# Splitting the first image's skip-connection update between GpSimd and VectorE, with the shared completion counters rebased

A Trainium2 kernel in raw Bass, reviewed for correctness before it was run.

## The reference

~~~python
import numpy as np
import jax
import jax.numpy as jnp
def _softmax(x, axis=-1):
    return jax.nn.softmax(x, axis=axis)
def _gelu(x):
    return jax.nn.gelu(x, approximate=True)
def _silu(x):
    return jax.nn.silu(x)
def _sigmoid(x):
    return jax.nn.sigmoid(x)
def _layernorm(x, axis=-1, eps=1e-05):
    m = jnp.mean(x, axis=axis, keepdims=True)
    v = jnp.var(x, axis=axis, keepdims=True)
    return (x - m) / jnp.sqrt(v + eps)
def _scatter_add(tgt, idx, src, axis=0):
    return tgt.at[idx].add(src)
def _segment_sum(src, seg, n):
    return jax.ops.segment_sum(src, seg, n)
kernel_name = 'mk_conv_seq_d2_conv_nhwc256_r2_77eefb'
def setup_inputs(seed: int=0):
    np.random.seed(seed)
    _w = jnp.asarray
    def _rec_inputs():
        import jax
        import jax.numpy as jnp
        _gk = jax.random.key(seed)
        x = -0.000125 + 0.9999 * jax.random.normal(jax.random.fold_in(_gk, 1), (2, 128, 128, 128), jnp.float32)
        return x
    x = _rec_inputs()
    def _L0_conv_setup():
        import jax, jax.numpy as jnp
        import numpy as np
        EPS = 1e-05
        LAM = 0.01
        NUM_BLOCKS = 8
        def layer_norm(x, g, b):
            mu = jnp.mean(x, axis=-1, keepdims=True)
            var = jnp.mean(jnp.square(x - mu), axis=-1, keepdims=True)
            return (x - mu) * jax.lax.rsqrt(var + EPS) * g + b
        def softshrink(v, lam):
            return jnp.where(jnp.abs(v) > lam, v - jnp.sign(v) * lam, jnp.zeros_like(v))
        def afno_filter(x, w1, b1, w2, b2):
            B, H, W, C = x.shape
            bs = C // NUM_BLOCKS
            xf = jnp.fft.rfft2(x, axes=(1, 2), norm='ortho')
            xf = xf.reshape(B, H, W // 2 + 1, NUM_BLOCKS, bs)
            xr, xi = (jnp.real(xf), jnp.imag(xf))
            o1r = jax.nn.relu(jnp.einsum('bhwni,nio->bhwno', xr, w1[0]) - jnp.einsum('bhwni,nio->bhwno', xi, w1[1]) + b1[0])
            o1i = jax.nn.relu(jnp.einsum('bhwni,nio->bhwno', xi, w1[0]) + jnp.einsum('bhwni,nio->bhwno', xr, w1[1]) + b1[1])
            o2r = jnp.einsum('bhwni,nio->bhwno', o1r, w2[0]) - jnp.einsum('bhwni,nio->bhwno', o1i, w2[1]) + b2[0]
            o2i = jnp.einsum('bhwni,nio->bhwno', o1i, w2[0]) + jnp.einsum('bhwni,nio->bhwno', o1r, w2[1]) + b2[1]
            o2r = softshrink(o2r, LAM)
            o2i = softshrink(o2i, LAM)
            yf = (o2r + 1j * o2i).reshape(B, H, W // 2 + 1, C)
            y = jnp.fft.irfft2(yf, s=(H, W), axes=(1, 2), norm='ortho')
            return y + x
        key = jax.random.key(seed)
        ks = jax.random.split(key, 16)
        B, H, W, C = (2, 128, 128, 128)
        bs = C // NUM_BLOCKS
        latent = 4 * C
        scale = 0.02
        return {'x': jax.random.normal(ks[0], (B, H, W, C), dtype=jnp.float32), 'n1_g': jnp.ones((C,), jnp.float32), 'n1_b': jnp.zeros((C,), jnp.float32), 'n2_g': jnp.ones((C,), jnp.float32), 'n2_b': jnp.zeros((C,), jnp.float32), 'w1': scale * jax.random.normal(ks[1], (2, NUM_BLOCKS, bs, bs), jnp.float32), 'b1': scale * jax.random.normal(ks[2], (2, NUM_BLOCKS, bs), jnp.float32), 'w2': scale * jax.random.normal(ks[3], (2, NUM_BLOCKS, bs, bs), jnp.float32), 'b2': scale * jax.random.normal(ks[4], (2, NUM_BLOCKS, bs), jnp.float32), 'mw1': jax.random.normal(ks[5], (C, latent), jnp.float32) / np.sqrt(C), 'mb1': jnp.zeros((latent,), jnp.float32), 'mw2': jax.random.normal(ks[6], (latent, C), jnp.float32) / np.sqrt(latent), 'mb2': jnp.zeros((C,), jnp.float32)}
    _L0_conv_all = _L0_conv_setup()
    _L0_conv_in = {k: v for k, v in _L0_conv_all.items() if k in ('n1_g', 'n1_b', 'n2_g', 'n2_b', 'w1', 'b1', 'w2', 'b2', 'mw1', 'mb1', 'mw2', 'mb2')}
    del _L0_conv_all
    def _L1_conv_setup():
        import jax, jax.numpy as jnp
        import numpy as np
        EPS = 1e-05
        LAM = 0.01
        NUM_BLOCKS = 8
        def layer_norm(x, g, b):
            mu = jnp.mean(x, axis=-1, keepdims=True)
            var = jnp.mean(jnp.square(x - mu), axis=-1, keepdims=True)
            return (x - mu) * jax.lax.rsqrt(var + EPS) * g + b
        def softshrink(v, lam):
            return jnp.where(jnp.abs(v) > lam, v - jnp.sign(v) * lam, jnp.zeros_like(v))
        def afno_filter(x, w1, b1, w2, b2):
            B, H, W, C = x.shape
            bs = C // NUM_BLOCKS
            xf = jnp.fft.rfft2(x, axes=(1, 2), norm='ortho')
            xf = xf.reshape(B, H, W // 2 + 1, NUM_BLOCKS, bs)
            xr, xi = (jnp.real(xf), jnp.imag(xf))
            o1r = jax.nn.relu(jnp.einsum('bhwni,nio->bhwno', xr, w1[0]) - jnp.einsum('bhwni,nio->bhwno', xi, w1[1]) + b1[0])
            o1i = jax.nn.relu(jnp.einsum('bhwni,nio->bhwno', xi, w1[0]) + jnp.einsum('bhwni,nio->bhwno', xr, w1[1]) + b1[1])
            o2r = jnp.einsum('bhwni,nio->bhwno', o1r, w2[0]) - jnp.einsum('bhwni,nio->bhwno', o1i, w2[1]) + b2[0]
            o2i = jnp.einsum('bhwni,nio->bhwno', o1i, w2[0]) + jnp.einsum('bhwni,nio->bhwno', o1r, w2[1]) + b2[1]
            o2r = softshrink(o2r, LAM)
            o2i = softshrink(o2i, LAM)
            yf = (o2r + 1j * o2i).reshape(B, H, W // 2 + 1, C)
            y = jnp.fft.irfft2(yf, s=(H, W), axes=(1, 2), norm='ortho')
            return y + x
        key = jax.random.key(seed)
        ks = jax.random.split(key, 16)
        B, H, W, C = (2, 128, 128, 128)
        bs = C // NUM_BLOCKS
        latent = 4 * C
        scale = 0.02
        return {'x': jax.random.normal(ks[0], (B, H, W, C), dtype=jnp.float32), 'n1_g': jnp.ones((C,), jnp.float32), 'n1_b': jnp.zeros((C,), jnp.float32), 'n2_g': jnp.ones((C,), jnp.float32), 'n2_b': jnp.zeros((C,), jnp.float32), 'w1': scale * jax.random.normal(ks[1], (2, NUM_BLOCKS, bs, bs), jnp.float32), 'b1': scale * jax.random.normal(ks[2], (2, NUM_BLOCKS, bs), jnp.float32), 'w2': scale * jax.random.normal(ks[3], (2, NUM_BLOCKS, bs, bs), jnp.float32), 'b2': scale * jax.random.normal(ks[4], (2, NUM_BLOCKS, bs), jnp.float32), 'mw1': jax.random.normal(ks[5], (C, latent), jnp.float32) / np.sqrt(C), 'mb1': jnp.zeros((latent,), jnp.float32), 'mw2': jax.random.normal(ks[6], (latent, C), jnp.float32) / np.sqrt(latent), 'mb2': jnp.zeros((C,), jnp.float32)}
    _L1_conv_all = _L1_conv_setup()
    _L1_conv_in = {k: v for k, v in _L1_conv_all.items() if k in ('n1_g', 'n1_b', 'n2_g', 'n2_b', 'w1', 'b1', 'w2', 'b2', 'mw1', 'mb1', 'mw2', 'mb2')}
    del _L1_conv_all
    return {'x': x, 'L0_conv_n1_g': _L0_conv_in['n1_g'], 'L0_conv_n1_b': _L0_conv_in['n1_b'], 'L0_conv_n2_g': _L0_conv_in['n2_g'], 'L0_conv_n2_b': _L0_conv_in['n2_b'], 'L0_conv_w1': _L0_conv_in['w1'], 'L0_conv_b1': _L0_conv_in['b1'], 'L0_conv_w2': _L0_conv_in['w2'], 'L0_conv_b2': _L0_conv_in['b2'], 'L0_conv_mw1': _L0_conv_in['mw1'], 'L0_conv_mb1': _L0_conv_in['mb1'], 'L0_conv_mw2': _L0_conv_in['mw2'], 'L0_conv_mb2': _L0_conv_in['mb2'], 'L1_conv_n1_g': _L1_conv_in['n1_g'], 'L1_conv_n1_b': _L1_conv_in['n1_b'], 'L1_conv_n2_g': _L1_conv_in['n2_g'], 'L1_conv_n2_b': _L1_conv_in['n2_b'], 'L1_conv_w1': _L1_conv_in['w1'], 'L1_conv_b1': _L1_conv_in['b1'], 'L1_conv_w2': _L1_conv_in['w2'], 'L1_conv_b2': _L1_conv_in['b2'], 'L1_conv_mw1': _L1_conv_in['mw1'], 'L1_conv_mb1': _L1_conv_in['mb1'], 'L1_conv_mw2': _L1_conv_in['mw2'], 'L1_conv_mb2': _L1_conv_in['mb2']}
def reference(x, L0_conv_n1_g, L0_conv_n1_b, L0_conv_n2_g, L0_conv_n2_b, L0_conv_w1, L0_conv_b1, L0_conv_w2, L0_conv_b2, L0_conv_mw1, L0_conv_mb1, L0_conv_mw2, L0_conv_mb2, L1_conv_n1_g, L1_conv_n1_b, L1_conv_n2_g, L1_conv_n2_b, L1_conv_w1, L1_conv_b1, L1_conv_w2, L1_conv_b2, L1_conv_mw1, L1_conv_mb1, L1_conv_mw2, L1_conv_mb2):
    import jax
    import jax.numpy as jnp
    def _L0_conv_ref(x, n1_g, n1_b, n2_g, n2_b, w1, b1, w2, b2, mw1, mb1, mw2, mb2):
        import jax, jax.numpy as jnp
        import numpy as np
        EPS = 1e-05
        LAM = 0.01
        NUM_BLOCKS = 8
        def layer_norm(x, g, b):
            mu = jnp.mean(x, axis=-1, keepdims=True)
            var = jnp.mean(jnp.square(x - mu), axis=-1, keepdims=True)
            return (x - mu) * jax.lax.rsqrt(var + EPS) * g + b
        def softshrink(v, lam):
            return jnp.where(jnp.abs(v) > lam, v - jnp.sign(v) * lam, jnp.zeros_like(v))
        def afno_filter(x, w1, b1, w2, b2):
            B, H, W, C = x.shape
            bs = C // NUM_BLOCKS
            xf = jnp.fft.rfft2(x, axes=(1, 2), norm='ortho')
            xf = xf.reshape(B, H, W // 2 + 1, NUM_BLOCKS, bs)
            xr, xi = (jnp.real(xf), jnp.imag(xf))
            o1r = jax.nn.relu(jnp.einsum('bhwni,nio->bhwno', xr, w1[0]) - jnp.einsum('bhwni,nio->bhwno', xi, w1[1]) + b1[0])
            o1i = jax.nn.relu(jnp.einsum('bhwni,nio->bhwno', xi, w1[0]) + jnp.einsum('bhwni,nio->bhwno', xr, w1[1]) + b1[1])
            o2r = jnp.einsum('bhwni,nio->bhwno', o1r, w2[0]) - jnp.einsum('bhwni,nio->bhwno', o1i, w2[1]) + b2[0]
            o2i = jnp.einsum('bhwni,nio->bhwno', o1i, w2[0]) + jnp.einsum('bhwni,nio->bhwno', o1r, w2[1]) + b2[1]
            o2r = softshrink(o2r, LAM)
            o2i = softshrink(o2i, LAM)
            yf = (o2r + 1j * o2i).reshape(B, H, W // 2 + 1, C)
            y = jnp.fft.irfft2(yf, s=(H, W), axes=(1, 2), norm='ortho')
            return y + x
        residual = x
        h = layer_norm(x, n1_g, n1_b)
        h = afno_filter(h, w1, b1, w2, b2)
        h = h + residual
        residual = h
        h = layer_norm(h, n2_g, n2_b)
        h = jax.nn.gelu(h @ mw1 + mb1, approximate=False)
        h = h @ mw2 + mb2
        return h + residual
    def _L1_conv_ref(x, n1_g, n1_b, n2_g, n2_b, w1, b1, w2, b2, mw1, mb1, mw2, mb2):
        import jax, jax.numpy as jnp
        import numpy as np
        EPS = 1e-05
        LAM = 0.01
        NUM_BLOCKS = 8
        def layer_norm(x, g, b):
            mu = jnp.mean(x, axis=-1, keepdims=True)
            var = jnp.mean(jnp.square(x - mu), axis=-1, keepdims=True)
            return (x - mu) * jax.lax.rsqrt(var + EPS) * g + b
        def softshrink(v, lam):
            return jnp.where(jnp.abs(v) > lam, v - jnp.sign(v) * lam, jnp.zeros_like(v))
        def afno_filter(x, w1, b1, w2, b2):
            B, H, W, C = x.shape
            bs = C // NUM_BLOCKS
            xf = jnp.fft.rfft2(x, axes=(1, 2), norm='ortho')
            xf = xf.reshape(B, H, W // 2 + 1, NUM_BLOCKS, bs)
            xr, xi = (jnp.real(xf), jnp.imag(xf))
            o1r = jax.nn.relu(jnp.einsum('bhwni,nio->bhwno', xr, w1[0]) - jnp.einsum('bhwni,nio->bhwno', xi, w1[1]) + b1[0])
            o1i = jax.nn.relu(jnp.einsum('bhwni,nio->bhwno', xi, w1[0]) + jnp.einsum('bhwni,nio->bhwno', xr, w1[1]) + b1[1])
            o2r = jnp.einsum('bhwni,nio->bhwno', o1r, w2[0]) - jnp.einsum('bhwni,nio->bhwno', o1i, w2[1]) + b2[0]
            o2i = jnp.einsum('bhwni,nio->bhwno', o1i, w2[0]) + jnp.einsum('bhwni,nio->bhwno', o1r, w2[1]) + b2[1]
            o2r = softshrink(o2r, LAM)
            o2i = softshrink(o2i, LAM)
            yf = (o2r + 1j * o2i).reshape(B, H, W // 2 + 1, C)
            y = jnp.fft.irfft2(yf, s=(H, W), axes=(1, 2), norm='ortho')
            return y + x
        residual = x
        h = layer_norm(x, n1_g, n1_b)
        h = afno_filter(h, w1, b1, w2, b2)
        h = h + residual
        residual = h
        h = layer_norm(h, n2_g, n2_b)
        h = jax.nn.gelu(h @ mw1 + mb1, approximate=False)
        h = h @ mw2 + mb2
        return h + residual
    def _gn(v, G=32, eps=1e-05):
        B_, H_, W_, C_ = v.shape
        g = v.reshape(B_, H_, W_, G, C_ // G)
        m = jnp.mean(g, axis=(1, 2, 4), keepdims=True)
        s = jnp.var(g, axis=(1, 2, 4), keepdims=True)
        return ((g - m) / jnp.sqrt(s + eps)).reshape(v.shape)
    def _ln_c(v, eps=1e-06):
        m = jnp.mean(v, axis=-1, keepdims=True)
        s = jnp.var(v, axis=-1, keepdims=True)
        return (v - m) / jnp.sqrt(s + eps)
    def _ln_t(v, eps=1e-05):
        m = jnp.mean(v, axis=-1, keepdims=True)
        s = jnp.var(v, axis=-1, keepdims=True)
        return (v - m) / jnp.sqrt(s + eps)
    def _to_tokens(v):
        B_, H_, W_, C_ = v.shape
        return v.reshape(B_, H_ * W_, C_)
    def _from_tokens(t, like):
        return t.reshape(like.shape)
    x = _L0_conv_ref(x, L0_conv_n1_g, L0_conv_n1_b, L0_conv_n2_g, L0_conv_n2_b, L0_conv_w1, L0_conv_b1, L0_conv_w2, L0_conv_b2, L0_conv_mw1, L0_conv_mb1, L0_conv_mw2, L0_conv_mb2)
    x = _L1_conv_ref(x, L1_conv_n1_g, L1_conv_n1_b, L1_conv_n2_g, L1_conv_n2_b, L1_conv_w1, L1_conv_b1, L1_conv_w2, L1_conv_b2, L1_conv_mw1, L1_conv_mb1, L1_conv_mw2, L1_conv_mb2)
    return x
_drawn_inputs = setup_inputs
def setup_inputs(seed=0):
    import zlib
    import numpy as np
    out = dict(_drawn_inputs(seed))
    spreads = {'L0_conv_n1_g': (1.0, 0.2),
     'L0_conv_n1_b': (0.0, 0.1),
     'L0_conv_n2_g': (1.0, 0.2),
     'L0_conv_n2_b': (0.0, 0.279),
     'L0_conv_mb1': (0.0, 0.267),
     'L0_conv_mb2': (0.0, 0.1),
     'L1_conv_n1_g': (1.0, 0.2),
     'L1_conv_n1_b': (0.0, 0.267),
     'L1_conv_n2_g': (1.0, 0.2),
     'L1_conv_n2_b': (0.0, 0.379),
     'L1_conv_mb1': (0.0, 0.381),
     'L1_conv_mb2': (0.0, 0.268)}
    factors = {'L0_conv_w1': 8.0,
     'L0_conv_b1': 8.0,
     'L0_conv_w2': 8.0,
     'L0_conv_b2': 6.823,
     'L1_conv_w1': 8.0,
     'L1_conv_b1': 8.0,
     'L1_conv_w2': 8.0,
     'L1_conv_b2': 8.0}
    for name, (base, spread) in spreads.items():
        noise = np.random.default_rng([zlib.crc32(name.encode()), seed]).standard_normal(out[name].shape)
        drawn = base * np.exp(spread * noise) if base else spread * noise
        out[name] = jnp.asarray(drawn.astype(out[name].dtype))
    for name, factor in factors.items():
        out[name] = (out[name] * factor).astype(out[name].dtype)
    return out
~~~

## The kernel before

This version passed the check below.

Parts that the change does not touch are left out, as marked.

~~~python
from contextlib import ExitStack
import numpy as np
import concourse.bass as bass
from concourse import mybir
F32 = mybir.dt.float32
F32R = mybir.dt.float32r
I32 = mybir.dt.int32
ALU = mybir.AluOpType
ACT = mybir.ActivationFunctionType
P = 128
IMAGES, LAYERS = 2, 2
H = W = C = 128
HALF = C // 2
BLOCK = 16
BLOCKS = HALF // BLOCK
LATENT = 4 * C
CHUNKS = LATENT // P
KWS = W // 2
ROWS = 4
TILES = H // ROWS
TOK = ROWS * W
GROUP = 4
CGROUPS = C // GROUP
BATCHES = KWS // GROUP
UNITS = 2 * BATCHES + 2
LN_EPS = 1e-5
LAM = 0.01
DC = float(np.sqrt(H * W))
MAGIC = float(0x5F3759DF - 2 ** 22 - 2 ** 30)
STEPS = [(layer, image) for layer in range(LAYERS) for image in range(IMAGES)]
LAG = 2
PRO_ACT = (7, 6, 6, 3)
CONSTS = 7 * P + 2 * BLOCKS
PAIRS = TILES // 2
EVEN = KWS + 1
PB = 8
Z_DVE0 = TILES - sum(PRO_ACT)
SPEC_IN = 16 * 4
RAW_IN = MLP_IN = 16 * 2
Y_CREDIT = 2
def row_of():
    h = np.arange(P)
    h[:HALF], h[HALF] = np.arange(1, HALF + 1), 0
    return h
def dft_constants():
    n = np.arange(P, dtype=np.float64)
    h = row_of().astype(np.float64)
    turn = 2 * np.pi / P
    scale = 1 / np.sqrt(P)
    k = np.arange(EVEN, dtype=np.float64)
    cos = np.cos(turn * np.outer(n, k)) * scale
    sin = np.sin(turn * np.outer(n, k)) * scale
# ... lines 53 to 67 left out
class Chain:
    def __init__(self, eng, sem):
        self.eng, self.sem, self.base, self.trip, self.n = eng, sem, 0, None, 0
    def add(self, ins):
        ins.then_inc(self.sem, 1)
        self.n += 1
    def settle(self):
        at = self.base + self.n
        self.eng.wait_ge(self.sem, at if self.trip is None else self.trip * self.per + at)
    def enter(self, trip, per, first):
        self.base, self.n, self.trip, self.per = self.base + self.n - first * per, 0, trip, per
# ... lines 79 to 81 left out
def afno(nc, x, consts, params, out):
    ctx = ExitStack()
    with ctx:
# ... lines 85 to 87 left out
        def size(shape):
            return int(np.prod(shape[1:])) * 4
        def sb(name, shape, dtype=F32):
            offset = top[0]
            top[0] = (offset + size(shape) + 31) // 32 * 32
            return at(name, shape, offset, dtype)
        def sem(name):
            return ctx.enter_context(nc.semaphore(name))
        resid = sb("resid", [P, H, C])
        zbuf_at = top[0]
        zbuf = sb("zbuf", [P, H, C])
        spec_at = top[0]
        spec = sb("spec", [P, KWS, 2, HALF, 2])
        spec_end = top[0]
        cst = sb("cst", [P, CONSTS])
        FW, FH, IH, DE, DO, IDENT, REVERSE = (cst[:, i * P:(i + 1) * P] for i in range(7))
        mask = cst[:, 7 * P:].rearrange("p (s b) -> p s b", s=2)
        w1s = sb("w1s", [P, 2, 2, 2, HALF])
        w2s = sb("w2s", [P, 2, 2, HALF])
        wraw = sb("wraw", [P, 2, 2, 2, BLOCK])
        vectors = sb("vectors", [P, 4, 2])
        gain64, beta64, b1v, dcbias = (vectors[:, i, :] for i in range(4))
        b2rep = sb("b2rep", [P, 2, 2, HALF])
        betarow = sb("betarow", [P, C])
        gain1 = sb("gain1", [P, C])
        columns = sb("columns", [P, 2 + CHUNKS])
        gain2, beta2, mb1 = columns[:, 0:1], columns[:, 1:2], columns[:, 2:]
        mb1f = sb("mb1f", [P, CHUNKS])
        stats = sb("stats", [P, 2, 4 * ROWS, 3])
        rstd = sb("rstd", [P, 2, 4 * ROWS])
        var = sb("var", [P, 4 * ROWS])
        shift = sb("shift", [P, 2, 2 * ROWS])
        nt0 = sb("nt0", [P, 4 * ROWS])
        xout_at = top[0]
        xout = sb("xout", [P, 2, ROWS, C])
        assert top[0] <= nc.sbuf_usable_end, (top[0], nc.sbuf_usable_end)
        mw1raw = at("mw1raw", [P, LATENT], xout_at + size([P, ROWS, C]))
        o = zbuf_at
        gsb = at("gsb", [P, 2, P, GROUP], o); o += size(gsb.shape)
        usb = at("usb", [P, 2, P, GROUP], o); o += size(usb.shape)
        osb = at("osb", [P, 2, P, GROUP], o); o += size(osb.shape)
        vsb = at("vsb", [P, 2, GROUP, 2, HALF], o); o += size(vsb.shape)
        csb = at("csb", [P, 2, GROUP, 2, HALF], o); o += size(csb.shape)
        nyq = at("nyq", [P, 2, P], o); o += size(nyq.shape)
        yedge = at("yedge", [P, 2, 2, HALF, 2], o); o += size(yedge.shape)
        tedge = at("tedge", [P, 2, 2, C], o); o += size(tedge.shape)
        assert o <= spec_at
        o = spec_at
        xnext = at("xnext", [P, 4, ROWS, C], o); o += size(xnext.shape)
# ... lines 137 to 143 left out
        mw2 = at("mw2", [P, CHUNKS, C], o); o += size(mw2.shape)
        mb2rep = at("mb2rep", [P, C], o); o += size(mb2rep.shape)
        assert o <= spec_end
        pst = at("pst", [P, TILES * ROWS, 3], o); o += size(pst.shape)
        prs = at("prs", [P, TILES * ROWS], o); o += size(prs.shape)
        pnm = at("pnm", [P, TILES * ROWS], o); o += size(pnm.shape)
        pva = at("pva", [P, PB * ROWS], o); o += size(pva.shape)
        pn0 = at("pn0", [P, PB * ROWS], o); o += size(pn0.shape)
        assert o <= spec_end
        ps = ctx.enter_context(nc.psum_tensor("ps", [P, 8, 512], F32))
        between = nc.dram_tensor("between", [IMAGES, H, W, C], F32).ap()
        cst_in, mask_in = sem("cst_in"), sem("mask_in")
        x_in = [sem(f"x_in{b}") for b in range(TILES // PB)]
        spec_in, gain_in, raw_in, mlp_in = sem("spec_in"), sem("gain_in"), sem("raw_in"), sem("mlp_in")
        spec_built, dc_mm, spec_done = sem("spec_built"), sem("dc_mm"), sem("spec_done")
        st_pro, z_dve, z_act, gz_done, r_done = (sem(n) for n in ("st_pro", "z_dve", "z_act", "gz_done", "r_done"))
        s1_mm, a_act, a_dve = (sem(n) for n in ("s1_mm", "a_act", "a_dve"))
        s2_mm, m1_mm, m2_mm = sem("s2_mm"), sem("m1_mm"), sem("m2_mm")
        g_out, e_out, u_out, o_out, v_out, y_done = sem("g_out"), sem("e_out"), sem("u_out"), sem("o_out"), sem("v_out"), sem("y_done")
        t_edge, x_mm = sem("t_edge"), sem("x_mm")
        ih_mm, v_act, v_dve = sem("ih_mm"), sem("v_act"), sem("v_dve")
        mlp_w, mlp_b_mm, mlp_b = sem("mlp_w"), sem("mlp_b_mm"), sem("mlp_b")
        iw_mm, h2_done, rs_done = sem("iw_mm"), sem("h2_done"), sem("rs_done")
        hn_done, t_mm, hi_out, lo_out = sem("hn_done"), sem("t_mm"), sem("hi_out"), sem("lo_out")
        f1_mm, gelu_out, f2_mm, y_out, x_out, mb2_done = (
            sem("f1_mm"), sem("gelu_out"), sem("f2_mm"), sem("y_out"), sem("x_out"), sem("mb2_done"))
        xn_in = [sem(f"xn_in{i}") for i in range(4)]
        x_st = [sem(f"x_st{i}") for i in range(2)]
        row0_in, row0_st = sem("row0_in"), sem("row0_st")
        dve_own = sem("dve_own")
        source = [x[0], x[1], between[0], between[1]]
        target = [between[0], between[1], out[0], out[1]]
        def tile_of(j, r):
            t = 2 * j + r // 2
            return t * -1 + (TILES - 1) if r % 2 else t
        def rows(dram, h0, n):
            return dram[bass.ds(h0, n), :, :].rearrange("h w c -> w h c")
        def transfers(sp, dram, tile, j, r, done, row0, store):
            last = isinstance(j, int) and 4 * j + r == TILES - 1
            h0 = tile_of(j, r) * ROWS + (1 if r % 2 == 0 or last else 0)
            whole = [(rows(dram, h0, ROWS - last), tile[:, 1:] if last else tile, done)]
            if last:
                whole.append((rows(dram, 0, 1), tile[:, 0:1], row0))
            for far, near, signal in whole:
                sp.dma_start(far if store else near, near if store else far).then_inc(signal, 16)
        block = ctx.enter_context(nc.Block())
        def inverse_std(dve, chain, m2, v, y, t):
            chain.add(dve.tensor_scalar(v, m2, -0.5 / C, -0.5 * LN_EPS, ALU.mult, ALU.add))
            chain.settle()
            chain.add(dve.tensor_scalar(y.bitcast(I32), v.bitcast(I32), -0.5, MAGIC, ALU.mult, ALU.add))
            for _ in range(3):
                chain.settle()
                chain.add(dve.tensor_tensor(t, y, y, ALU.mult))
                chain.settle()
# ... lines 198 to 201 left out
        def spectrum_of(n):
            return n if isinstance(n, int) and n < 2 else n - 2
        def place(c):
            return c % HALF, c // HALF
# ... lines 206 to 208 left out
        def evict_v(copy, cg, r):
            return copy(zbuf[:, :, bass.ds(GROUP * cg, GROUP)], ps[:, r].rearrange("p (i h) -> p h i", i=GROUP))
        @block.sync
        def _(sp):
            def load_spectral(layer):
                p = params[layer]
                sp.dma_start(wraw[:, :, :, :, :], p["blocks"]).then_inc(spec_in, 16)
                sp.dma_start(vectors[:, 0:3, :], p["vectors"]).then_inc(spec_in, 16)
                sp.dma_start(b2rep[:, :, :, :], p["b2"].unsqueeze(0).to_broadcast([P, 2, 2, HALF])).then_inc(spec_in, 16)
                sp.dma_start(betarow[0:1, :], p["n1_b"]).then_inc(spec_in, 16)
            def load_gain(layer):
                sp.dma_start(gain1[:, :], params[layer]["n1_g"].to_broadcast([P, C])).then_inc(gain_in, 16)
            def load_raw(layer):
                sp.dma_start(mw1raw[:, :], params[layer]["mw1"]).then_inc(raw_in, 16)
                sp.dma_start(columns[:, :], params[layer]["columns"]).then_inc(raw_in, 16)
            def load_mlp(layer):
                p = params[layer]
                sp.dma_start(mw2[:, :, :], p["mw2"].rearrange("(m k) c -> k m c", m=CHUNKS)).then_inc(mlp_in, 16)
                sp.dma_start(mb2rep[:, :], p["mb2"].to_broadcast([P, C])).then_inc(mlp_in, 16)
            n = PB * ROWS
            load_spectral(0)
            sp.dma_start(resid[:, 0:n, :], rows(source[0], 1, n)).then_inc(x_in[0], 16)
            load_gain(0)
            sp.dma_start(resid[:, n:2 * n, :], rows(source[0], n + 1, n)).then_inc(x_in[1], 16)
            sp.dma_start(resid[:, HALF, :], source[0][0]).then_inc(row0_in, 16)
            sp.dma_start(resid[:, HALF + 1:3 * n, :], rows(source[0], HALF + 1, n - 1)).then_inc(x_in[2], 16)
            sp.dma_start(resid[:, 3 * n:, :], rows(source[0], 3 * n, n)).then_inc(x_in[3], 16)
            for s, (layer, _) in enumerate(STEPS):
                last = s == len(STEPS) - 1
                sp.wait_ge(r_done, TILES * (s + 1))
                if s:
                    for i in range(2):
                        sp.wait_ge(x_st[i], 16 * (TILES // 2) * s)
                    sp.wait_ge(row0_st, 16 * s)
                load_raw(layer)
                sp.wait_ge(ih_mm, CGROUPS * (s + 1))
                load_mlp(layer)
                if not last and STEPS[s + 1][0] != layer:
                    load_gain(layer + 1)
                    load_spectral(layer + 1)
                def load(j, r):
                    sp.wait_ge(r_done, TILES * (s + 1) + 4 * j + r - 3)
                    transfers(sp, source[s + 1], xnext[:, r], j, r, xn_in[r], row0_in, False)
                def store(j, r):
                    sp.wait_ge(x_out, TILES * s + 4 * j + r + 1)
                    transfers(sp, target[s], xout[:, r % 2], j, r, x_st[r % 2], row0_st, True)
                if not last:
                    for r in range(4):
                        load(0, r)
                    with sp.Fori(1, TILES // 4 - 1) as j:
                        for r in range(4):
                            store(j - 1, r)
                            load(j, r)
                    for r in range(4):
                        store(TILES // 4 - 2, r)
                        load(TILES // 4 - 1, r)
                else:
                    with sp.Fori(0, TILES // 4 - 1) as j:
                        for r in range(4):
                            store(j, r)
                for r in range(4):
                    store(TILES // 4 - 1, r)
            for i in range(2):
                sp.wait_ge(x_st[i], 16 * (TILES // 2) * len(STEPS))
            sp.wait_ge(row0_st, 16 * len(STEPS))
        @block.tensor
        def _(pe):
# ... lines 276 to 283 left out
            def dft_w(s):
                pe.wait_ge(z_dve, Z_DVE0 + TILES * s)
                pe.wait_ge(z_act, sum(PRO_ACT))
                for cg in range(CGROUPS):
                    if cg >= 4:
                        pe.wait_ge(a_dve if cg % 2 else a_act, CGROUPS // 2 * s + (cg - 4) // 2 + 1)
                    for i in range(GROUP):
                        mm = pe.matmul(ps[:, 2 + cg % 4, P * i:P * i + P], zbuf[:, :, GROUP * cg + i], FW,
# ... lines 292 to 339 left out
            def filter_(s):
                pe.wait_ge(a_act, CGROUPS // 2 * (s + 1))
                pe.wait_ge(a_dve, CGROUPS // 2 * (s + 1))
                pe.wait_ge(y_out, Y_CREDIT + TILES * s)
                pe.wait_ge(spec_done, 1 + s // IMAGES)
# ... lines 345 to 361 left out
            def idft_h(s):
                pe.wait_ge(y_done, (UNITS + 1) * (s + 1))
                for cg in range(CGROUPS):
                    if cg >= 4:
                        pe.wait_ge(v_dve if cg % 2 else v_act, CGROUPS // 2 * s + (cg - 4) // 2 + 1)
                    for i in range(GROUP):
                        ch, q = place(GROUP * cg + i)
# ... lines 369 to 414 left out
            def mlp(s):
                pe.wait_ge(v_act, CGROUPS // 2 * (s + 1))
                pe.wait_ge(v_dve, CGROUPS // 2 * (s + 1))
                pe.wait_ge(mlp_b, s + 1)
                idft_w(s, 0)
# ... lines 420 to 453 left out
        def _(act):
            def a_out(s, q, j, r):
                act.wait_ge(s1_mm, CGROUPS * s + CGROUPS // 2 * q + 4 * j + r + 1)
                evict_a(act.copy, q, 4 * j + r, r).then_inc(a_act, 1)
            def g_copy(s, n, q, first=False):
# ... lines 459 to 476 left out
            def v_out_(s, cg, r):
                act.wait_ge(ih_mm, CGROUPS * s + cg + 1)
                evict_v(act.copy, cg, r).then_inc(v_act, 1)
            def normal(s, j, r, part):
# ... lines 481 to 485 left out
                for i in (2 * part, 2 * part + 1):
                    row = resid[:, bass.ds(ROWS * tile_of(j, r) + i, 1), :].rearrange("p h c -> p (h c)")
                    ins = act.activation(hn[:, r % 2, i, :], row, ACT.Identity,
                                         bias=shift[:, r // 2, r % 2 * ROWS + i:r % 2 * ROWS + i + 1],
# ... lines 490 to 507 left out
                    act.wait_ge(f2_mm, TILES * s + n - 1)
                act.activation(gel[:, r % 2, m, :], ps[:, 2 + m % 2], ACT.Gelu, bias=mb1f[:, m:m + 1]).then_inc(
                    gelu_out, 1)
            act.dma_start(cst[:, CONSTS - 2 * BLOCKS:], consts[:, CONSTS - 2 * BLOCKS:]).then_inc(mask_in, 16)
            act.dma_start(cst[:, :CONSTS - 2 * BLOCKS], consts[:, :CONSTS - 2 * BLOCKS]).then_inc(cst_in, 16)
            for b in range(TILES // PB):
                act.wait_ge(st_pro, b + 1)
                for t in range(PB - PRO_ACT[b], PB):
                    for i in range(ROWS):
                        h = (PB * b + t) * ROWS + i
                        ins = act.activation(zbuf[:, h, :], resid[:, h, :], ACT.Identity,
                                             bias=pnm[:, h:h + 1], scale=prs[:, h:h + 1])
                    ins.then_inc(z_act, 1)
            for s in range(len(STEPS)):
                if s:
                    act.wait_ge(r_done, TILES * (s + 1))
                for q in range(2):
                    with act.Fori(0, CGROUPS // 8) as j:
                        for r in (0, 2):
                            a_out(s, q, j, r)
                act.wait_ge(r_done, TILES * (s + 1))
                g_copy(s, 0, 0, first=True)
                g_copy(s, 1, 1, first=True)
                for q in range(2):
                    e_copy(s, q, q)
                    o_relu(s, q, q, first=True)
                for q in range(2):
                    e_copy(s, 2 + q, q, kws=1)
                    o_relu(s, 2 + q, q, kws=1)
                    if q == 0:
                        g_copy(s, 4, 0)
                def batch(b, last=False):
                    n = 2 * b + 2
                    g_copy(s, n + 1, 1)
                    e_copy(s, n, 0)
                    o_relu(s, n, 0)
# ... lines 544 to 546 left out
                    o_relu(s, n + 1, 1)
                with act.Fori(1, BATCHES - 1) as b:
                    batch(b)
                batch(BATCHES - 1, last=True)
                with act.Fori(0, CGROUPS // 4) as j:
                    for r in (0, 2):
                        v_out_(s, 4 * j + r, r)
# ... lines 554 to 587 left out
        def _(dve):
            own = Chain(dve, dve_own)
            def build_spectral(n):
                dve.wait_ge(spec_in, SPEC_IN * (n + 1))
                if n:
                    dve.wait_ge(ih_mm, CGROUPS * n * IMAGES)
                re, im = slice(0, HALF), slice(HALF, P)
                jobs = [(w1s[:, 0], wraw[:, 0], [(re, 0, 0, 0), (re, 1, 1, 0), (im, 0, 1, 1), (im, 1, 0, 0)]),
# ... lines 596 to 609 left out
                for q in range(2):
                    for kind in range(2):
                        t = w1s[:, kind, q].rearrange("p r c -> p (r c)")
                        own.add(dve.tensor_scalar(t, t, gain64[:, q:q + 1], None, ALU.mult))
                own.settle()
                dve.nop().then_inc(spec_done, 1)
            def bn(buf, row, to):
# ... lines 617 to 623 left out
            for b in range(TILES // PB):
# ... lines 625 to 627 left out
                h0 = PB * ROWS * b
                own_rows = slice(h0, h0 + PB * ROWS)
                for t in range(PB):
                    h = h0 + ROWS * t
                    own.add(bn(resid, h, pst[:, h:h + ROWS, :]))
                own.settle()
                inverse_std(dve, own, pst[:, own_rows, 2], pva[:, :], prs[:, own_rows], pn0[:, :])
                own.add(dve.scalar_tensor_tensor(pnm[:, own_rows], pst[:, own_rows, 1], -1.0, prs[:, own_rows],
                                                 ALU.mult, ALU.mult))
                own.settle()
                dve.nop().then_inc(st_pro, 1)
                for t in range(PB - PRO_ACT[b]):
                    for i in range(ROWS):
                        h = h0 + ROWS * t + i
                        ins = dve.tensor_scalar(zbuf[:, h, :], resid[:, h, :], pst[:, h, 1:2], prs[:, h:h + 1],
                                                ALU.subtract, ALU.mult)
                    ins.then_inc(z_dve, 1)
            def a_out(s, q, j, r):
                dve.wait_ge(s1_mm, CGROUPS * s + CGROUPS // 2 * q + 4 * j + r + 1)
                evict_a(dve.tensor_copy, q, 4 * j + r, r).then_inc(a_dve, 1)
            def combine(s, n, q, kws=GROUP):
                dve.wait_ge(e_out, UNITS * s + n + 1)
                odd = ps[:, 2 + q, EVEN * kws:P * kws].rearrange("p (k j) -> p k j", j=kws)
                u = usb[:, q].rearrange("p k j -> p (k j)")[:, 0:P * kws].rearrange("p (k j) -> p k j", j=kws)
                ops = (ALU.add, ALU.subtract) if kws > 1 else (ALU.subtract, ALU.add)
                dve.tensor_tensor(u[:, EVEN:], u[:, 1:KWS], odd, ops[1])
                ins = dve.tensor_tensor(u[:, 1:KWS], u[:, 1:KWS], odd, ops[0])
                ins.then_inc(u_out, 1)
            def shrink(s, n, b, q, kws=GROUP):
                dve.wait_ge(m2_mm, UNITS * s + n + 1)
                bias = b2rep[:, q].rearrange("p r c -> p (r c)").unsqueeze(1).to_broadcast([P, kws, P])
                v = vsb[:, q].rearrange("p j r c -> p j (r c)")[:, 0:kws]
                cl = csb[:, q].rearrange("p j r c -> p j (r c)")[:, 0:kws]
                src = ps[:, 4 + q, 0:P * kws].rearrange("p (j k) -> p j k", j=kws)
                dve.tensor_tensor(v, src, bias, ALU.add).then_inc(v_out, 1)
                dve.wait_ge(v_out, UNITS * s + n + 1)
                own.add(dve.tensor_scalar(cl, v, -LAM, LAM, ALU.max, ALU.min))
                own.settle()
                v, cl = vsb[:, q], csb[:, q]
                if kws == 1 or isinstance(b, int) and b == 0:
                    edge = yedge[:, 0 if kws > 1 else 1, :, :, q]
                    ins = dve.tensor_tensor(edge, v[:, 0], cl[:, 0], ALU.subtract)
                    if kws == 1:
                        ins.then_inc(y_done, 1)
                        return
                    own.add(ins)
                    dst, v, cl = spec[:, 1:GROUP, :, :, q], v[:, 1:], cl[:, 1:]
                else:
                    dst = spec[:, bass.ds(GROUP * b, GROUP), :, :, q]
                dve.tensor_tensor(dst, v, cl, ALU.subtract).then_inc(y_done, 1)
            def edges(s):
                dve.wait_ge(y_done, (UNITS + 1) * s + 4)
                own.settle()
                shift = yedge[0:1, 0, 0].rearrange("p c q -> p q c")
                own.add(dve.tensor_tensor(shift, shift, betarow[0:1, :].rearrange("p (q c) -> p q c", q=2), ALU.add))
                own.settle()
                for i, op in enumerate((ALU.add, ALU.subtract)):
                    ins = dve.tensor_tensor(tedge[:, i], yedge[:, :, 0].rearrange("p k c q -> p k (c q)"),
                                            yedge[:, :, 1].rearrange("p k c q -> p k (c q)"), op)
                ins.then_inc(t_edge, 1)
            def edges_out(s):
                dve.wait_ge(x_mm, s + 1)
                dve.tensor_scalar(spec[:, 0].rearrange("p r c q -> p (r c q)"), ps[:, 6, 0:2 * C], 0.5, None,
                                  ALU.mult).then_inc(y_done, 1)
            def v_out_(s, cg, r):
                dve.wait_ge(ih_mm, CGROUPS * s + cg + 1)
                evict_v(dve.tensor_copy, cg, r).then_inc(v_dve, 1)
            def split_weights(s):
# ... lines 696 to 698 left out
                dve.scalar_tensor_tensor(mw1l[:, :], mw1raw[:, :], gain2[:, 0:1], mw1h[:, :].bitcast(F32),
                                         ALU.mult, ALU.subtract).then_inc(mlp_w, 1)
            def shift_bias(s):
                dve.wait_ge(mlp_b_mm, s + 1)
                dve.tensor_tensor(mb1f[:, :], ps[:, 7, 0:CHUNKS], mb1[:, :], ALU.add).then_inc(mlp_b, 1)
            def rows_of(buf, j, r, n=ROWS, i=0):
                return buf[:, bass.ds(ROWS * tile_of(j, r) + i, n), :].rearrange("p h c -> p (h c)")
            def h2(s, i, h):
                dve.wait_ge(iw_mm, PAIRS * s + 2 * i + h + 1)
                last = isinstance(i, int) and 2 * i + h == PAIRS - 1
                top, low = (resid[:, bass.ds(ROWS * tile_of(i, 2 * h + e), ROWS), :] for e in range(2))
                even = ps[:, 6].rearrange("p (h c) -> p h c", h=ROWS)
                odd = ps[:, 7].rearrange("p (h c) -> p h c", h=ROWS)
                own.add(dve.tensor_tensor(top, even, top, ALU.add))
                if last:
                    dve.tensor_tensor(low[:, 0:1], odd[:, 0:1], low[:, 0:1], ALU.add)
                    own.add(dve.tensor_tensor(low[:, 1:], even[:, 2::-1], low[:, 1:], ALU.add))
                    own.settle()
                    dve.tensor_tensor(top[:, 0:3], odd[:, :0:-1], top[:, 0:3], ALU.add)
                    ins = dve.tensor_tensor(low[:, 1:], low[:, 1:], odd[:, 1:], ALU.subtract)
                else:
                    own.add(dve.tensor_tensor(low, even[:, ::-1], low, ALU.add))
                    own.settle()
                    dve.tensor_tensor(top, odd[:, ::-1], top, ALU.add)
                    ins = dve.tensor_tensor(low, low, odd, ALU.subtract)
                ins.then_inc(h2_done, 2)
            def lower(s, n, r):
                dve.wait_ge(hi_out, TILES * s + n + 1)
                dve.tensor_tensor(htl[:, r % 2, :], ps[:, 4 + r % 2], hth[:, r % 2, :].bitcast(F32),
                                  ALU.subtract).then_inc(lo_out, 1)
            def z_new(i, h, e):
                for k in range(ROWS):
                    row = 2 * ROWS + e * ROWS + k
                    ins = dve.tensor_scalar(rows_of(zbuf, i, 2 * h + e, 1, k), xnext[:, 2 * h + e, k, :],
                                            stats[:, h, row, 1:2], rstd[:, h, row:row + 1],
                                            ALU.subtract, ALU.mult)
                ins.then_inc(z_dve, 1)
            for s in range(len(STEPS)):
                last = s == len(STEPS) - 1
                if s:
                    dve.wait_ge(r_done, TILES * (s + 1))
                for q in range(2):
                    with dve.Fori(0, CGROUPS // 8) as j:
                        for r in (1, 3):
                            a_out(s, q, j, r)
                combine(s, 0, 0)
                combine(s, 1, 1)
                shrink(s, 0, 0, 0)
                combine(s, 2, 0, kws=1)
                shrink(s, 1, 0, 1)
                combine(s, 3, 1, kws=1)
                shrink(s, 2, BATCHES, 0, kws=1)
                combine(s, 4, 0)
                shrink(s, 3, BATCHES, 1, kws=1)
                edges(s)
                def batch(b, last=False):
                    for q in range(2):
                        if not (last and q):
                            combine(s, 2 * b + 3 + q, 1 - q)
                        shrink(s, 2 * b + 2 + q, b, q)
                batch(1)
                edges_out(s)
                with dve.Fori(2, BATCHES - 1) as b:
                    own.enter(b, 2, 2)
                    batch(b)
                own.leave(BATCHES - 1)
                batch(BATCHES - 1, last=True)
                shift_bias(s)
                with dve.Fori(0, CGROUPS // 4) as j:
                    for r in (1, 3):
                        v_out_(s, 4 * j + r, r)
                def pair(i, h):
                    q = 2 * i + h
                    known = q if isinstance(i, int) else 4
                    main = known < PAIRS
                    nxt = not last and known >= LAG
# ... lines 775 to 791 left out
                    if main or nxt:
                        own.add(ins)
                        own.settle()
                        a, b = 0 if main else 2 * ROWS, 4 * ROWS if nxt else 2 * ROWS
                        inverse_std(dve, own, stats[:, h, a:b, 2], var[:, a:b], rstd[:, h, a:b], nt0[:, a:b])
                    if main:
                        dve.scalar_tensor_tensor(shift[:, h], stats[:, h, 0:2 * ROWS, 1], -1.0, rstd[:, h, 0:2 * ROWS],
                                                 ALU.mult, ALU.mult).then_inc(rs_done, 1)
                    if nxt:
                        z_new(i - 1, h, 0)
# ... lines 802 to 806 left out
                pair(0, 1)
                with dve.Fori(1, PAIRS // 2 - 1) as i:
                    own.enter(i, 2 * 14, 1)
                    for h in range(2):
                        pair(i, h)
                own.leave(PAIRS // 2 - 1)
                for q in range(PAIRS - 2, PAIRS + LAG):
                    pair(q // 2, q % 2)
                if s + 1 < len(STEPS) and STEPS[s + 1][0] != STEPS[s][0]:
                    build_spectral(STEPS[s + 1][0])
        @block.gpsimd
        def _(pool):
            def scale(h0, tmp):
                z = zbuf[:, h0, :]
                g = gain1[:, :].unsqueeze(1).to_broadcast([P, ROWS, C])
                pool.tensor_tensor(tmp, z, g, ALU.mult).then_inc(gz_done, 1)
            def residual(h0, xtile, tmp):
                pool.tensor_tensor(resid[:, h0, :], xtile, tmp, ALU.add).then_inc(r_done, 1)
            pool.wait_ge(gain_in, 16)
            done = [0, 0]
            for t in range(TILES):
                who = 0 if t % PB < PB - PRO_ACT[t // PB] else 1
                done[who] += 1
                pool.wait_ge((z_dve, z_act)[who], done[who])
                if t >= 2:
                    pool.wait_ge(r_done, t - 1)
                h = slice(ROWS * t, ROWS * t + ROWS)
                scale(h, xout[:, t % 2])
                pool.wait_ge(gz_done, t + 1)
                residual(h, resid[:, h, :], xout[:, t % 2])
            for s in range(len(STEPS)):
                last = s == len(STEPS) - 1
                if not last and STEPS[s + 1][0] != STEPS[s][0]:
                    pool.wait_ge(gain_in, 16 * 2)
                pool.wait_ge(mlp_in, MLP_IN * (s + 1))
                def x_new(s, j, r):
                    n = 4 * j + r
                    pool.wait_ge(y_out, Y_CREDIT + TILES * s + n + 1)
                    pool.wait_ge(mb2_done, TILES * s + n + 1)
                    first = 2 * ROWS * j + r // 2 * ROWS
                    if r % 2:
                        first = first * -1 + (H - ROWS)
                    t = resid[:, bass.ds(first, ROWS), :].rearrange("p h c -> p (h c)")
                    y = xout[:, r % 2].rearrange("p h c -> p (h c)")
                    pool.tensor_tensor(y, y, t, ALU.add).then_inc(x_out, 1)
                def bias(s, j, r):
                    t = resid[:, bass.ds(ROWS * tile_of(j, r), ROWS), :]
                    b = mb2rep[:, :].unsqueeze(1).to_broadcast([P, ROWS, C])
                    pool.tensor_tensor(t, t, b, ALU.add).then_inc(mb2_done, 1)
                def tile(j, r):
                    n = 4 * j + r
                    known = n if isinstance(j, int) else 8
                    nxt = not last
                    main = known < TILES
                    m = n - 4
                    again = nxt and known >= 4
                    if again:
                        h0 = bass.ds(ROWS * tile_of(j - 1, r), ROWS)
                        pool.wait_ge(z_dve, Z_DVE0 + TILES * s + m + 1)
                        pool.wait_ge(r_done, TILES * (s + 1) + m - 1)
                        scale(h0, gz[:, r % 2])
                    if 4 <= known < TILES + 4:
                        x_new(s, j - 1, r)
                    if again:
                        pool.wait_ge(gz_done, TILES * (s + 1) + m + 1)
                        pool.wait_ge(x_out, TILES * s + m + 1)
                    if 2 <= known <= TILES + 1:
                        pool.wait_ge(hn_done, TILES * s + n - 1)
                        bias(s, j + (r - 2) // 4, (r - 2) % 4)
                    if again:
                        residual(h0, xnext[:, r], gz[:, r % 2])
                for n in range(8):
                    tile(n // 4, n % 4)
                with pool.Fori(2, TILES // 4) as j:
                    for r in range(4):
                        tile(j, r)
                for n in range(TILES, TILES + 4):
                    tile(n // 4, n % 4)
    return nc
_PARAMS = ["n1_g", "n1_b", "n2_g", "n2_b", "w1", "b1", "w2", "b2", "mw1", "mb1", "mw2", "mb2"]
def kernel(**inputs):
    import numpy as _np
    import concourse.bacc as _bacc
    from concourse import mybir as _mybir
    from concourse.bass_utils import run_bass_kernel_spmd as _run
    nc = _bacc.Bacc("TRN2", target_bir_lowering=False, num_devices=1)
    arrays = {}
    def given(name, a):
        a = _np.ascontiguousarray(a)
        arrays[f"in_{name}_dram"] = a
        return nc.dram_tensor(f"in_{name}_dram", a.shape, _mybir.dt.from_np(a.dtype), kind="ExternalInput").ap()
# ... lines 898 to 918 left out
    out = nc.dram_tensor("out_0_dram", (IMAGES, H, W, C), _mybir.dt.float32, kind="ExternalOutput").ap()
# ... lines 920 to 923 left out
~~~

## The change

Before the first step, GpSimd alone formed `x + z * gain1` for all 32 row tiles, and ScalarE could not start the H transform until it had finished. The change gives the last eight tiles to VectorE, which does one after each pair of W-transform evictions, with its own scratch `gz0` and its own semaphore `r_dve`. GpSimd keeps 24 tiles, so the waits on `r_done` and `gz_done` in the steps are rebased from 32 to `R_POOL0`. ScalarE then waits for both counters before it overwrites the normalised image.

~~~diff
--- before.py
+++ after.py
@@ -33,8 +33,10 @@
 CONSTS = 7 * P + 2 * BLOCKS
 PAIRS = TILES // 2
 EVEN = KWS + 1
 PB = 8
+R_DVE = 8
+R_POOL0 = TILES - R_DVE
 Z_DVE0 = TILES - sum(PRO_ACT)
 SPEC_IN = 16 * 4
 RAW_IN = MLP_IN = 16 * 2
 Y_CREDIT = 2
@@ -117,8 +119,9 @@
         rstd = sb("rstd", [P, 2, 4 * ROWS])
         var = sb("var", [P, 4 * ROWS])
         shift = sb("shift", [P, 2, 2 * ROWS])
         nt0 = sb("nt0", [P, 4 * ROWS])
+        gz0 = sb("gz0", [P, ROWS, C])
         xout_at = top[0]
         xout = sb("xout", [P, 2, ROWS, C])
         assert top[0] <= nc.sbuf_usable_end, (top[0], nc.sbuf_usable_end)
         mw1raw = at("mw1raw", [P, LATENT], xout_at + size([P, ROWS, C]))
@@ -155,9 +158,10 @@
         cst_in, mask_in = sem("cst_in"), sem("mask_in")
         x_in = [sem(f"x_in{b}") for b in range(TILES // PB)]
         spec_in, gain_in, raw_in, mlp_in = sem("spec_in"), sem("gain_in"), sem("raw_in"), sem("mlp_in")
         spec_built, dc_mm, spec_done = sem("spec_built"), sem("dc_mm"), sem("spec_done")
-        st_pro, z_dve, z_act, gz_done, r_done = (sem(n) for n in ("st_pro", "z_dve", "z_act", "gz_done", "r_done"))
+        st_pro, z_dve, z_act, gz_done, r_done, r_dve = (
+            sem(n) for n in ("st_pro", "z_dve", "z_act", "gz_done", "r_done", "r_dve"))
         s1_mm, a_act, a_dve = (sem(n) for n in ("s1_mm", "a_act", "a_dve"))
         s2_mm, m1_mm, m2_mm = sem("s2_mm"), sem("m1_mm"), sem("m2_mm")
         g_out, e_out, u_out, o_out, v_out, y_done = sem("g_out"), sem("e_out"), sem("u_out"), sem("o_out"), sem("v_out"), sem("y_done")
         t_edge, x_mm = sem("t_edge"), sem("x_mm")
@@ -234,9 +238,9 @@
             sp.dma_start(resid[:, HALF + 1:3 * n, :], rows(source[0], HALF + 1, n - 1)).then_inc(x_in[2], 16)
             sp.dma_start(resid[:, 3 * n:, :], rows(source[0], 3 * n, n)).then_inc(x_in[3], 16)
             for s, (layer, _) in enumerate(STEPS):
                 last = s == len(STEPS) - 1
-                sp.wait_ge(r_done, TILES * (s + 1))
+                sp.wait_ge(r_done, R_POOL0 + TILES * s)
                 if s:
                     for i in range(2):
                         sp.wait_ge(x_st[i], 16 * (TILES // 2) * s)
                     sp.wait_ge(row0_st, 16 * s)
@@ -246,9 +250,9 @@
                 if not last and STEPS[s + 1][0] != layer:
                     load_gain(layer + 1)
                     load_spectral(layer + 1)
                 def load(j, r):
-                    sp.wait_ge(r_done, TILES * (s + 1) + 4 * j + r - 3)
+                    sp.wait_ge(r_done, R_POOL0 + TILES * s + 4 * j + r - 3)
                     transfers(sp, source[s + 1], xnext[:, r], j, r, xn_in[r], row0_in, False)
                 def store(j, r):
                     sp.wait_ge(x_out, TILES * s + 4 * j + r + 1)
                     transfers(sp, target[s], xout[:, r % 2], j, r, x_st[r % 2], row0_st, True)
@@ -519,14 +523,15 @@
                                              bias=pnm[:, h:h + 1], scale=prs[:, h:h + 1])
                     ins.then_inc(z_act, 1)
             for s in range(len(STEPS)):
                 if s:
-                    act.wait_ge(r_done, TILES * (s + 1))
+                    act.wait_ge(r_done, R_POOL0 + TILES * s)
                 for q in range(2):
                     with act.Fori(0, CGROUPS // 8) as j:
                         for r in (0, 2):
                             a_out(s, q, j, r)
-                act.wait_ge(r_done, TILES * (s + 1))
+                act.wait_ge(r_done, R_POOL0 + TILES * s)
+                act.wait_ge(r_dve, R_DVE)
                 g_copy(s, 0, 0, first=True)
                 g_copy(s, 1, 1, first=True)
                 for q in range(2):
                     e_copy(s, q, q)
@@ -644,8 +649,18 @@
                     ins.then_inc(z_dve, 1)
             def a_out(s, q, j, r):
                 dve.wait_ge(s1_mm, CGROUPS * s + CGROUPS // 2 * q + 4 * j + r + 1)
                 evict_a(dve.tensor_copy, q, 4 * j + r, r).then_inc(a_dve, 1)
+            def residual(t):
+                if t == R_POOL0:
+                    dve.wait_ge(gain_in, 16)
+                    dve.wait_ge(z_dve, Z_DVE0)
+                    dve.wait_ge(z_act, sum(PRO_ACT))
+                h = slice(ROWS * t, ROWS * t + ROWS)
+                g = gain1[:, :].unsqueeze(1).to_broadcast([P, ROWS, C])
+                own.add(dve.tensor_tensor(gz0[:, :, :], zbuf[:, h, :], g, ALU.mult))
+                own.settle()
+                dve.tensor_tensor(resid[:, h, :], resid[:, h, :], gz0[:, :, :], ALU.add).then_inc(r_dve, 1)
             def combine(s, n, q, kws=GROUP):
                 dve.wait_ge(e_out, UNITS * s + n + 1)
                 odd = ps[:, 2 + q, EVEN * kws:P * kws].rearrange("p (k j) -> p k j", j=kws)
                 u = usb[:, q].rearrange("p k j -> p (k j)")[:, 0:P * kws].rearrange("p (k j) -> p k j", j=kws)
@@ -735,13 +750,19 @@
                 ins.then_inc(z_dve, 1)
             for s in range(len(STEPS)):
                 last = s == len(STEPS) - 1
                 if s:
-                    dve.wait_ge(r_done, TILES * (s + 1))
+                    dve.wait_ge(r_done, R_POOL0 + TILES * s)
                 for q in range(2):
-                    with dve.Fori(0, CGROUPS // 8) as j:
-                        for r in (1, 3):
-                            a_out(s, q, j, r)
+                    if s == 0:
+                        for j in range(CGROUPS // 8):
+                            for r in (1, 3):
+                                a_out(s, q, j, r)
+                            residual(R_POOL0 + q * CGROUPS // 8 + j)
+                    else:
+                        with dve.Fori(0, CGROUPS // 8) as j:
+                            for r in (1, 3):
+                                a_out(s, q, j, r)
                 combine(s, 0, 0)
                 combine(s, 1, 1)
                 shrink(s, 0, 0, 0)
                 combine(s, 2, 0, kws=1)
@@ -823,9 +844,9 @@
             def residual(h0, xtile, tmp):
                 pool.tensor_tensor(resid[:, h0, :], xtile, tmp, ALU.add).then_inc(r_done, 1)
             pool.wait_ge(gain_in, 16)
             done = [0, 0]
-            for t in range(TILES):
+            for t in range(R_POOL0):
                 who = 0 if t % PB < PB - PRO_ACT[t // PB] else 1
                 done[who] += 1
                 pool.wait_ge((z_dve, z_act)[who], done[who])
                 if t >= 2:
@@ -862,14 +883,14 @@
                     again = nxt and known >= 4
                     if again:
                         h0 = bass.ds(ROWS * tile_of(j - 1, r), ROWS)
                         pool.wait_ge(z_dve, Z_DVE0 + TILES * s + m + 1)
-                        pool.wait_ge(r_done, TILES * (s + 1) + m - 1)
+                        pool.wait_ge(r_done, R_POOL0 + TILES * s + m - 1)
                         scale(h0, gz[:, r % 2])
                     if 4 <= known < TILES + 4:
                         x_new(s, j - 1, r)
                     if again:
-                        pool.wait_ge(gz_done, TILES * (s + 1) + m + 1)
+                        pool.wait_ge(gz_done, R_POOL0 + TILES * s + m + 1)
                         pool.wait_ge(x_out, TILES * s + m + 1)
                     if 2 <= known <= TILES + 1:
                         pool.wait_ge(hn_done, TILES * s + n - 1)
                         bias(s, j + (r - 2) // 4, (r - 2) % 4)
~~~

## The check

The check is the build for the chip, then a run in the instruction-level simulator with its race detector on. The run must end, and the outputs must be finite and agree with the reference within bounds. The ways it can end:

A. it passes
B. a data race: two accesses to the same memory (SBUF, PSUM or DRAM) that nothing orders, a PSUM bank conflict among them
C. a semaphore race: a wait that different increments can meet, or an increment or clear that is not ordered with a wait and can change what the wait sees
D. deadlock or hang: instructions wait on each other for ever, whether the build finds the cycle, the simulator stops, or the run times out
E. NaN or inf turns up in an output or on the way
F. wrong values: finite, but they differ from the reference by more than the check allows
G. a read of memory that was never written or still holds another tile's data, or an access out of bounds
H. the build refuses the kernel: no space, an operand or instruction that the hardware rules do not allow, or a check of the builder such as low-precision accumulation
I. the chip stops the program with an error

## The review, before the run

**Counts.** `CGROUPS` is 32, so `R_POOL0 + q * CGROUPS // 8 + j` gives 24..27 for q=0 and 28..31 for q=1. That is eight tiles and eight `r_dve` increments, matching `R_DVE`. GpSimd's prologue covers 0..23, so no tile is missed or done twice.

**`r_done`.** It gets 24 in the prologue, then 32 in each of steps 0 to 2: 24, 56, 88, 120.
- The step-entry waits `R_POOL0 + TILES * s` ask for exactly these values on sync, ScalarE and VectorE. The last asks for 120, which is reached.
- `load` waits for 24 + 32s + 4j + r − 3, which is the release of the same `xnext` slot four tiles earlier.
- GpSimd's `m - 1` wait protects `gz[:, r % 2]` at distance two.
- `gz_done` has the same base and its wait matches.
- No omitted line visibly needs `r_done`. A stale wait there would be the only way to break these counts.

**`zbuf` reuse.** `gsb` and its neighbours overlay about the first 25 KB of `zbuf`, and `v_out_` later rewrites all of it. ScalarE now waits for `r_done` and for `act.wait_ge(r_dve, R_DVE)` before the first `g_copy`. Later writers of that area follow through `e_out`, `m2_mm` and `ih_mm`. Safe.

**`residual(t)` inputs.**
- It waits for `z_dve` ≥ 10 and `z_act` ≥ 22. These cover z tiles 29..31 from ScalarE and also ScalarE's reads of `resid` before the in-place write.
- VectorE computed its statistics from `resid`, so the input loads are already ordered for it.
- `gain_in` ≥ 16 covers `gain1`. The next gain load follows `ih_mm` of step 1, far behind.

**`gz0`.** Write-then-read is ordered by `own.add` and `own.settle()`. The next tile's overwrite follows the earlier read on the same in-order engine. `combine` already relies on this when its second operation overwrites `u[:, 1:KWS]`, which the first reads.

**`resid` afterwards.** `h2` reads tiles 24..31 on VectorE. The `r_dve` wait on ScalarE, then `g_copy`, the matmuls and `e_out` order it behind the update.

**`spec` and `xout`.** `residual` does not use `pst`, `prs` or `pnm`, so the evictions may overwrite them. `mw1raw` aliases `xout[:, 1]`; GpSimd's last prologue use ends by `r_done` = 24, so sync's earlier `load_raw` is safe.

**Deadlock.** VectorE waits for nothing from GpSimd in step 0. Its z waits are already met once `s1_mm` advances. PE's wait for evictions is only delayed.

**Chain counter.** The eight new `own.add` calls are in unrolled Python with no trip set. The `Fori` at later steps contains no `own` operation, and the later `enter` takes its base from the running count.

**Shapes and numerics.** Operands are `[P, 4, 128]` fp32 starting at partition 0, with the broadcast gain GpSimd already used. The arithmetic is the same.

**Least trusted: space.** From offset 0:
- three 64 KiB buffers make 196608 bytes;
- the small tensors through `nt0` bring it to 206656;
- `gz0` brings it to 208704;
- `xout` brings it to 212800.

The Trainium skill's SBUF page gives roughly 208 KiB usable, 224 less 16 for descriptor scratch, which is 212992. That leaves 192 bytes. The starting value of `top` is in omitted lines, so a reserved area above 192 bytes would trip `assert top[0] <= nc.sbuf_usable_end`. A small reserve still fits.

Chances: A 84%, B 4%, C 1%, D 2%, E 0.5%, F 1%, G 0.5%, H 6.5%, I 0.5%.

Forecast: A

## The result

The version failed with a data race.

~~~text
RaceCondition: Single-core race (core 0)
WRITE(gz0_67) without proper synchronization with prior op READ(gz0_67) which is DVE instruction #186, but this WRITE is only synchronized with DVE instructions through #185.
Prior Instruction I-9764 : DVE TensorTensor wait:S[dve_own]>=111 out=[dt.float32@resid_49_set+12288:[[16384, 128], [1, 512]]] in=[dt.float32@resid_49_set+12288:[[16384, 128], [1, 512]], dt.float32@gz0_67_set:[[512, 128], [1, 512]]] op=AluOpType.add  update:S[r_dve]++1
Current Instruction I-9769 : DVE TensorTensor out=[dt.float32@gz0_67_set:[[512, 128], [1, 512]]] in=[dt.float32@zbuf_50_set+12800:[[16384, 128], [1, 512]], dt.float32@gain1_59_set:[[128, 128], [0, 4], [1, 128]]] op=AluOpType.mult  update:S[dve_own]++1
~~~

## The repair

A later version passed the same check. Against the failing version:

~~~diff
--- before.py
+++ after.py
@@ -649,18 +649,20 @@
                     ins.then_inc(z_dve, 1)
             def a_out(s, q, j, r):
                 dve.wait_ge(s1_mm, CGROUPS * s + CGROUPS // 2 * q + 4 * j + r + 1)
                 evict_a(dve.tensor_copy, q, 4 * j + r, r).then_inc(a_dve, 1)
             def residual(t):
                 if t == R_POOL0:
                     dve.wait_ge(gain_in, 16)
                     dve.wait_ge(z_dve, Z_DVE0)
                     dve.wait_ge(z_act, sum(PRO_ACT))
+                else:
+                    dve.wait_ge(r_dve, t - R_POOL0)
                 h = slice(ROWS * t, ROWS * t + ROWS)
                 g = gain1[:, :].unsqueeze(1).to_broadcast([P, ROWS, C])
                 own.add(dve.tensor_tensor(gz0[:, :, :], zbuf[:, h, :], g, ALU.mult))
                 own.settle()
                 dve.tensor_tensor(resid[:, h, :], resid[:, h, :], gz0[:, :, :], ALU.add).then_inc(r_dve, 1)
             def combine(s, n, q, kws=GROUP):
                 dve.wait_ge(e_out, UNITS * s + n + 1)
                 odd = ps[:, 2 + q, EVEN * kws:P * kws].rearrange("p (k j) -> p k j", j=kws)
                 u = usb[:, q].rearrange("p k j -> p (k j)")[:, 0:P * kws].rearrange("p (k j) -> p k j", j=kws)
~~~

## Why

**The fault.** All eight calls of `residual(t)` share one scratch buffer, `gz0`. Each call writes it with a multiply that increments `dve_own`, settles, then reads it with the add:

`dve.tensor_tensor(resid[:, h, :], resid[:, h, :], gz0[:, :, :], ALU.add).then_inc(r_dve, 1)`

In the failing version only ScalarE waits on `r_dve`. VectorE never does, so nothing tells it that the add has finished reading before the next call rewrites `gz0`. This is a write after a read on one engine.

**Reading the message.** The prior instruction touches `resid` at offset 12288, which is 24 × 512, so it is the add of tile 24. The current one reads `zbuf` at 12800, which is 25 × 512, so it is the multiply of tile 25. The add carries `wait:S[dve_own]>=111`, the settle on its own multiply. That settle accounts for "only synchronized with DVE instructions through #185". The add itself is #186, one past that point. The multiply of tile 25 is printed with no wait at all.

**No indirect path closes the gap.** Before tile 25 VectorE runs the evictions of groups 5 and 7, which wait on `s1_mm`. PE, before group 7, waits for `a_dve` at (7 − 4) // 2 + 1 = 2. That is the eviction of group 3, which comes before the multiply and add of tile 24. The round trip through PE therefore ends ahead of #185 and cannot cover #186.

The same lag holds at all seven reuses, tiles 25 to 31. Each multiply follows the eviction of some group cg, and PE's wait reaches only cg − 4, which precedes the previous tile's `residual`. The tool stopped at the first reuse, so the other six were not reported.

**The repair.** It adds one branch:

`dve.wait_ge(r_dve, t - R_POOL0)`

Tile 25 waits for 1, the increment of tile 24's add, and so on up to tile 31, which waits for 7. Only these adds increment `r_dve`, so each value names one add. The wait stands before the multiply and covers every reuse. Tile 24 needs none, since `gz0` is a separate allocation with no earlier user. This is a real ordering edge, so it cures the race that the check reported. Both added lines serve it, and nothing else was changed.

The repaired version passed with the rebased `r_done` and `gz_done` waits, the `gz0` allocation and ScalarE's `r_dve` wait as they were. None of these was a fault in this check.

**Not settled.** `combine` also overwrites `u[:, 1:KWS]` right after another VectorE instruction read it, and the earlier version passed. There the overwriting instruction also reads the bytes it replaces and follows directly. Which of these differences, if any, the detector allows for is not shown. Giving the add to `own` and settling before the next multiply should also order the two, provided `r_dve` is still raised for ScalarE after the add has completed; that is not run.

## On a chip

Harm on a chip is unlikely but not excluded by any run: the two eviction copies stand between the add and the next multiply on the same VectorE queue. The Trainium skill's page on DVE perf modes says one intervening VectorE instruction was enough to remove even the measured stale read-after-write; it gives no measurement of a write after a read, so only the checker's objection is shown.

## The review in hindsight

The step that went wrong is: "The next tile's overwrite follows the earlier read on the same in-order engine." It assumed that program order on VectorE satisfies the race detector, and supported this only by analogy: "`combine` already relies on this". That pattern differs, because there the overwriter also reads the bytes it replaces and comes immediately after the reader.

The code offered a nearer model. GpSimd's prologue, doing the same multiply and add through a scratch, carries `if t >= 2:` and `pool.wait_ge(r_done, t - 1)` before rewriting its two-slot `xout`. The review itself noted that "GpSimd's `m - 1` wait protects `gz[:, r % 2]` at distance two". Moving that work to VectorE with one slot kept the reuse and dropped the wait.

Listing who waits on `r_dve` would have shown ScalarE alone. Tracing `dve_own` would have shown that the settle covers the multiply and not the add.

The least-trusted place went to space, which the repaired version shows to be sufficient. The counter arithmetic, the tile coverage and the ScalarE gate held up.

## What to carry to other kernels

When work moves from one engine to another, carry over every wait that protected its scratch buffer, including waits on the engine's own semaphore. For a scratch used in a loop, check both edges: write before read within a trip, and read before the next trip's write. A settle on the producer does not cover the consumer that comes after it. If the consumer's increment goes to a semaphore that its own engine never waits on, find a path that does cover it, and count how far any round trip through another engine lags.
